# A change to a kernel

A Trainium2 kernel in raw Bass. Each change is traced through the code before it is run; then its result is given, and at the end why.

## The inputs

The reference program's inputs, by name, type and shape:

~~~text
x: float32 [3125, 256]
src: int32 [50000]
dst: int32 [50000]
edge_weight: float32 [50000]
L0_gnn_weight: float32 [256, 256]
L0_ffn_gate_w: float32 [256, 16]
L0_ffn_gate_b: float32 [16]
L0_ffn_w1: float32 [16, 256, 512]
L0_ffn_b1: float32 [16, 512]
L0_ffn_w2: float32 [16, 512, 256]
L0_ffn_b2: float32 [16, 256]
L0_ffn_gamma: float32 [256]
L0_ffn_beta: float32 [256]
L1_gnn_weight: float32 [512, 256]
L1_gnn_bias: float32 [256]
L1_ffn_Wg: float32 [256, 8]
L1_ffn_bg: float32 [8]
L1_ffn_W1: float32 [8, 256, 512]
L1_ffn_b1: float32 [8, 512]
L1_ffn_W2: float32 [8, 512, 256]
L1_ffn_b2: float32 [8, 256]
L2_gnn_Wq: float32 [2, 256, 256]
L2_gnn_Wk: float32 [2, 256, 256]
L2_gnn_Wv: float32 [2, 256, 256]
L2_gnn_Wo: float32 [2, 256, 256]
L2_gnn_ln_g: float32 [2, 256]
L2_gnn_ln_b: float32 [2, 256]
L2_gnn_w1: float32 [256, 1024]
L2_gnn_b1: float32 [1024]
L2_gnn_w2: float32 [1024, 256]
L2_gnn_b2: float32 [256]
L2_ffn_gate_w: float32 [256, 8]
L2_ffn_gate_b: float32 [8]
L2_ffn_W1: float32 [8, 256, 512]
L2_ffn_b1: float32 [8, 512]
L2_ffn_W2: float32 [8, 512, 256]
L2_ffn_b2: float32 [8, 256]
L3_gnn_W_in: float32 [256, 256]
L3_gnn_b_in: float32 [256]
L3_gnn_W1: float32 [3, 256, 256]
L3_gnn_b1: float32 [3, 256]
L3_gnn_g1: float32 [3, 256]
L3_gnn_be1: float32 [3, 256]
L3_gnn_W2: float32 [3, 256, 256]
L3_gnn_b2: float32 [3, 256]
L3_gnn_g_out: float32 [3, 256]
L3_gnn_b_out: float32 [3, 256]
L3_ffn_router_w: float32 [32, 256]
L3_ffn_router_b: float32 [32]
L3_ffn_W1: float32 [32, 256, 64]
L3_ffn_b1: float32 [32, 64]
L3_ffn_W2: float32 [32, 64, 256]
L3_ffn_b2: float32 [32, 256]
~~~

## The kernel

This version passes the check below. Parts that the changes do not touch are left out, as marked.

~~~python
import concourse.bass as bass
from concourse import mybir
from contextlib import ExitStack, contextmanager
FP = mybir.dt.float32
BF = mybir.dt.bfloat16
I32 = mybir.dt.int32
U32 = mybir.dt.uint32
ALU = mybir.AluOpType
ACT = mybir.ActivationFunctionType
AX = mybir.AxisListType
P = 128
D = 256
# ... lines 13 to 15 left out
NPAD = NT * P
# ... lines 17 to 26 left out
CHUNKS = -(-((P * COLS + NT * (P - 1)) // P) // EU) * EU
# ... lines 28 to 34 left out
HEADS = 8
# ... lines 36 to 43 left out
GS = 4
# ... lines 45 to 48 left out
def steps(eng, n, unroll, lag, step):
    for i in range(unroll):
        step(i, i, 0)
    if n // unroll > 1:
        with eng.Fori(1, n // unroll) as k:
            for j in range(unroll):
                step(unroll * k + j, j, k)
    for i in range(n // unroll * unroll, n + lag):
        step(i, i % unroll, i // unroll)
# ... lines 58 to 72 left out
    def sem(self, name):
        self.sems.append(self.nc.alloc_semaphore(f"{name}_{self.nc.next_id()}"))
        return self.sems[-1]
    def sb(self, name, shape, dt=FP):
        return self.stack.enter_context(self.nc.sbuf_tensor(f"{name}_{self.nc.next_id()}", shape, dt))
# ... lines 78 to 80 left out
        st = Stage(nc, stack)
# ... lines 82 to 108 left out
class Core:
    def __init__(self, nc, st):
# ... lines 111 to 114 left out
        self.before = st.sb("before", [P, P])
        self.banks = st.stack.enter_context(nc.psum_tensor("banks", [P, 8 * 512], FP))
        self.ps = [self.banks[:, i * 512:(i + 1) * 512] for i in range(8)]
        self.table = nc.dram_tensor("table", (NPAD, D), FP, kind="Internal").ap()
# ... lines 119 to 123 left out
        self.parked = nc.dram_tensor("parked", (P, NT * D), FP, kind="Internal").ap()
# ... lines 125 to 130 left out
def tile_rows(table, t):
    return table[bass.ds(t * P, P), :]
def make_constants(nc, K):
    with stage(nc) as st:
        ii = st.sb("ii", [P, PIECES], I32)
        made, ready, chain = st.sem("made"), st.sem("ready"), st.sem("chain")
        with nc.Block() as block:
            @block.gpsimd
            def _(pool):
# ... lines 140 to 145 left out
                nc.gpsimd.affine_select(out=K.before[:, :], in_=K.ones[:, :], compare_op=ALU.is_ge, fill=0.0,
# ... lines 147 to 185 left out
def count_products(nc, K, bufs, parts, bins):
    rc = bufs[2]
    nc.tensor.matmul(K.ps[0][:, 0:bins], K.ones[0:parts, :], rc[:, :], start=True, stop=True)
    return nc.tensor.matmul(K.ps[1][0:parts, 0:bins], K.before[0:parts, 0:parts], rc[:, :], start=True, stop=True)
def bin_starts(nc, K, dve, link, total, cols, bufs, rows, counted):
# ... lines 191 to 196 left out
    V.tensor_tensor(rc[:, 1:bins], G[:, 1:bins], G[:, 0:bins - 1], ALU.subtract).then_inc(rows, 1)
# ... lines 198 to 219 left out
def place(nc, K, total, picks, parts, bins, cols, slots, chunk_bin):
    with stage(nc) as st:
# ... lines 222 to 230 left out
        chain, rows, counted = st.sem("chain"), st.sem("rows_counted"), st.sem("all_counted")
        compared = [st.sem("compared"), st.sem("binned")]
        with nc.Block() as block:
            @block.tensor
            def _(pe):
                pe.wait_ge(rows, 1)
# ... lines 237 to 239 left out
            def _(dve):
                link = linker(dve, chain)
                V = nc.vector
                bin_starts(nc, K, dve, link, total, cols, st_bufs, rows, counted)
# ... lines 244 to 257 left out
class Scatter:
    def __init__(self, nc, st, table, row, pay):
        self.nc, self.table, self.row, self.pay, self.words = nc, table, row, pay, table.shape[1]
        self.landed = [st.sem(f"landed{h}") for h in range(4)]
        self.next, self.sent = 0, [0] * 4
    def columns(self, pool, count, ready=None):
        W = self.words
        for n in range(count):
# ... lines 266 to 273 left out
            self.nc.gpsimd.indirect_dma_start(self.table, bass.IndirectOffsetOnAxis(ap=self.row[:, c:c + 1], axis=0),
# ... lines 275 to 330 left out
class Digits:
# ... lines 332 to 336 left out
    def fill(self, nc, K, link):
        V, L, J = nc.vector, self.L, self.J
        three = lambda x: x[:, :].rearrange("p (j l) -> p j l", l=L)
        V.tensor_scalar(self.late[:, :, :], K.before[:, :].unsqueeze(1).broadcast_to([P, 4, P]), -1.0, None, ALU.add)
        V.tensor_copy(three(self.less), K.before[:, 0:L].unsqueeze(1).broadcast_to([P, J, L]))
        link(V.tensor_reduce(self.one[:, :], K.ident[:, :].rearrange("p (j l) -> p l j", l=L), AX.X, ALU.add))
        link(V.tensor_copy(three(self.same), self.one[:, :].unsqueeze(1).broadcast_to([P, J, L])))
        link(V.tensor_tensor(three(self.prior), three(self.same), three(K.before)[:, :, 0:1].broadcast_to([P, J, L]),
# ... lines 345 to 400 left out
def rank(nc, K, digits, low, high, N, starts, row, slots, beside):
# ... lines 402 to 410 left out
    with stage(nc) as st:
# ... lines 412 to 457 left out
        with stage(nc) as st2:
# ... lines 459 to 463 left out
            chain, rows, totalled, begun, cut, evened, steps_done = (
                st2.sem(x) for x in ("chain", "rows", "totalled", "begun", "cut", "evened", "steps_done"))
            with nc.Block() as block:
# ... lines 467 to 470 left out
                def _(pe):
                    pe.wait_ge(rows, 1)
# ... lines 473 to 477 left out
                def _(dve):
# ... lines 479 to 483 left out
                    V.tensor_tensor(rc[:, 1:N], S_end[:, 1:N], S_end[:, 0:N - 1], ALU.subtract).then_inc(rows, 1)
# ... lines 485 to 513 left out
        with stage(nc) as st3:
# ... lines 515 to 519 left out
            turned, copied, paired, masked, muted, looked, picked, reduced, chain, ready = (
                st3.sem(x) for x in ("turned", "copied", "paired", "masked", "muted", "looked", "picked", "reduced", "chain",
# ... lines 522 to 525 left out
            with nc.Block() as block:
# ... lines 527 to 530 left out
                def _(pe):
                    for i in range(UNITS + 2):
                        if i < UNITS:
# ... lines 534 to 539 left out
                            last.then_inc(turned, 1)
# ... lines 541 to 568 left out
                def _(act):
                    def step(i, j, k):
                        if runs(i, UNITS):
                            act.wait_ge(turned, i + 1)
                            wait_count(act, looked, i - 3)
                            nc.scalar.activation(loT[:, j, :], K.ps[j % 2][:, 0:half], ACT.Copy).then_inc(copied, 1)
                        if runs(i - 1, UNITS):
                            jj = (j - 1) % 2
                            act.wait_ge(paired, i)
                            wait_count(act, looked, i - 2)
                            nc.scalar.activation(twin[:, jj, 0:half], K.ps[2 + 2 * jj][:, 0:half], ACT.Relu)\
                                .then_inc(masked, 1)
                    steps(act, UNITS, 4, 1, step)
                @block.vector
                def _(dve):
                    link = linker(dve, chain)
                    V = nc.vector
                    for i in range(UNITS + 3):
                        if 0 <= i - 1 < UNITS:
# ... lines 588 to 590 left out
                            V.tensor_tensor(twin[:, c % 2, half:2 * half].rearrange("p (b e) -> p b e", e=P),
                                            K.ps[3 + 2 * (c % 2)][:, 0:half].rearrange("p (b e) -> p b e", e=P),
                                            K.before[:, :].unsqueeze(1).broadcast_to([P, UB, P]), ALU.mult).then_inc(muted, 1)
# ... lines 594 to 659 left out
def number_chunks(nc, K, ends, beside):
    with stage(nc) as st:
        flat, past = st.sb("flat", [NT, NT + 1]), st.sb("past", [NT, CHUNKS])
        fresh, nth = st.sb("fresh", [1, CHUNKS + 1]), st.sb("nth", [1, CHUNKS + 1])
        third_i = st.sb("third_i", [1, CHUNKS + 1], I32)
        third, turn_of, other = (st.sb(x, [1, CHUNKS + 1]) for x in ("third", "turn_of", "other"))
        to = Chunks(st)
        chain, numbered, kept = st.sem("chain"), st.sem("numbered"), st.sem("kept")
        compared = [st.sem("compared"), st.sem("binned")]
        with nc.Block() as block:
# ... lines 670 to 681 left out
            def _(dve):
                link = linker(dve, chain)
                def of_group(buf, at):
                    return buf[:, at:at + CHUNKS].rearrange("p (g c) -> p g c", c=GS)
                link(nc.vector.memset(fresh[:, :], 1.0))
                chunk_bins(nc, K, dve, link, ends, flat, past, compared, nth[:, 0:CHUNKS])
                link(nc.vector.tensor_copy(to.bin, of_group(nth, 0)))
                link(nc.vector.tensor_tensor(fresh[:, 1:CHUNKS], nth[:, 1:CHUNKS], nth[:, 0:CHUNKS - 1], ALU.not_equal))
                link(nc.vector.tensor_tensor_scan(nth[:, :], fresh[:, :], fresh[:, :], 0.0, ALU.add, ALU.max))
                link(nc.vector.tensor_scalar(third_i[:, :], nth[:, :], 171.0, None, ALU.mult))
                link(nc.vector.tensor_scalar(third_i[:, :], third_i[:, :], 9, None, ALU.logical_shift_right))
                link(nc.vector.tensor_copy(third[:, :], third_i[:, :]))
                link(nc.vector.scalar_tensor_tensor(turn_of[:, :], third[:, :], -float(SUMS), nth[:, :], ALU.mult, ALU.add))
# ... lines 695 to 711 left out
def load_keys(nc, K, src, dst, weight, of_bin, of_node, bins, nodes, digits):
    with stage(nc) as st:
# ... lines 714 to 719 left out
        with nc.Block() as block:
            @block.sync
            def _(sp):
# ... lines 723 to 726 left out
                for n, (table, _) in enumerate(tables):
                    sp.dma_start(table.rearrange("(p s) w -> p (s w)", p=P), blank[n][:, :]).then_inc(filled, 16)
# ... lines 729 to 736 left out
            def _(dve):
# ... lines 738 to 759 left out
                for rows, words in ((bins, (parts[2], parts[3], wf)), (nodes, (raw[0], parts[3], raw[1]))):
                    pay3 = rows.pay[:, :].rearrange("p (c w) -> p c w", w=3)
# ... lines 762 to 769 left out
def read_table(nc, table, out, chunk_table=None, chunks=None):
    with stage(nc) as st:
        back = st.sem("back")
        with nc.Block() as block:
            @block.sync
            def _(sp):
                sp.dma_start(out, table.rearrange("(p s) w -> p (s w)", p=P)).then_inc(back, 16)
# ... lines 777 to 794 left out
def build_adjacency(nc, K):
    QUADS = PIECES // 4
    RQ = 3
    HELD = 2 * NT
    with stage(nc) as st:
# ... lines 800 to 814 left out
        with nc.Block() as block:
            @block.vector
            def _(dve):
                nc.vector.memset(zeros[:, :], 0.0)
                nc.vector.memset(K.banks[:, :], 0.0).then_inc(cleared, 1)
                def step(i, j, k):
                    wait_count(dve, summed, 4 * (i - RQ + 1) + 1 if not isinstance(i, int) or i >= RQ else 0)
                    nc.vector.tensor_tensor(lanes[:, j, :, :], K.iota[:, 0:P].unsqueeze(1).broadcast_to([P, 4, P]),
                                            pay3[:, bass.ds(4 * i, 4), 1].unsqueeze(2).broadcast_to([P, 4, P]), ALU.is_equal)
                    for q in range(4):
                        last = nc.vector.tensor_scalar(spans[:, j, q, :], K.iota[:, 0:SPAN_S],
                                                       pay[:, bass.ds(12 * i + 3 * q, 1)],
                                                       pay[:, bass.ds(12 * i + 3 * q + 2, 1)], ALU.is_equal, ALU.mult)
                    last.then_inc(placed, 1)
                steps(dve, QUADS, RQ, 0, step)
            @block.tensor
            def _(pe):
                pe.sem_inc(summed, 1)
                pe.wait_ge(cleared, 1)
                def step(i, j, k):
                    _, marks = nc.values_load_multi_w_load_instructions(
                        K.piece_bin[0:1, bass.ds(4 * i, 4)], [mybir.EngineType.PE], min_val=1, max_val=BINS,
                        skip_runtime_bounds_check_because="number_pieces writes at least one and at most BINS")
                    pe.wait_ge(placed, i + 1)
                    for q, v in enumerate(marks):
                        pe.wait_ge(evacuated, v & 511)
                        nc.tensor.matmul(K.banks[:, bass.ds((v % 16) * SPAN_S, SPAN_S)], lanes[:, j, q, :], spans[:, j, q, :],
                                         start=False, stop=True, skip_group_check=True).then_inc(summed, 1)
                steps(pe, QUADS, RQ, 0, step)
# ... lines 844 to 878 left out
class Ring:
    R, SLICE = 5, 5
    def __init__(self, nc, K, st):
        self.K, self.slices, self.groups = K, NT // self.SLICE, -(-NS // 2)
        self.buffer = st.sb("ring", [P, self.R, 2, self.SLICE * SPAN_S])
        self.loaded = [st.sem(f"loaded{j}") for j in range(self.R)]
        self.passes = 0
    def fetch(self, queue, n):
        g, s = divmod(n, self.slices)
        strips = min(2, NS - 2 * g)
        queue.dma_start(self.buffer[:, n % self.R, 0:strips, :],
                        self.K.adjacency[2 * g:2 * g + strips, :, s * self.SLICE * SPAN_S:(s + 1) * self.SLICE * SPAN_S]
                        .rearrange("m p f -> p m f")).then_inc(self.loaded[n % self.R], 16)
    def ahead(self, queue):
        for n in range(self.R):
            self.fetch(queue, n)
    def landed(self, pe, n):
        per_pass = self.groups * self.slices // self.R
        pe.wait_ge(self.loaded[n % self.R], 16 * (self.passes * per_pass + n // self.R + 1))
def spmm(nc, K, x, out, ring, beside=None):
    R, SLICE, GROUPS, slices = ring.R, ring.SLICE, ring.groups, ring.slices
    with stage(nc) as st:
# ... lines 901 to 903 left out
        with nc.Block() as block:
# ... lines 905 to 909 left out
            def _(sp):
                for n in range(R, GROUPS * slices):
                    sp.wait_ge(used, n - R + 1)
                    ring.fetch(sp, n)
            @block.tensor
            def _(pe):
                for g in range(GROUPS):
# ... lines 917 to 920 left out
                    for s in range(slices):
                        n = g * slices + s
                        ring.landed(pe, n)
                        for q in range(SLICE):
                            t = s * SLICE + q
                            for o in range(KD):
                                last = nc.tensor.matmul(
                                    K.ps[2 * (g % 2) + o][:, 0:wd], x[:, t * D + o * P:t * D + (o + 1) * P],
                                    ring.buffer[:, n % R, 0:wd // cols, q * SPAN_S:q * SPAN_S + cols],
# ... lines 930 to 948 left out
def layer_norm(nc, K, src, dst, affine=None, residual=False, beside=None, ahead=None, landed=None):
    with stage(nc) as st:
# ... lines 951 to 958 left out
        with nc.Block() as block:
# ... lines 960 to 977 left out
            def _(dve):
# ... lines 979 to 981 left out
                steps(dve, NT, 5, 0, statistics)
# ... lines 983 to 1010 left out
                steps(dve, NT, 5, last_op, normalise)
def dense(nc, K, sources, weights, bias, outs, norm=None, ahead=None, beside=None):
    width = sum(o[0] for o in outs)
    nsrc = len(sources)
    tables = [o for o in outs if o[1] in ("table", "both")]
    with stage(nc) as st:
# ... lines 1017 to 1024 left out
        staged, turned, copied, summed, written = (st.sem(n) for n in ("staged", "turned", "copied", "summed", "written"))
# ... lines 1026 to 1035 left out
        with nc.Block() as block:
# ... lines 1037 to 1043 left out
            def _(sp):
# ... lines 1045 to 1053 left out
                def step(t, j4, k):
                    j = j4 % 2
                    sp.wait_ge(written, t + 1)
                    for n, (wd, kind, target, _f) in enumerate(tables):
                        tab, src = (target, ring[:, j, n, 0:wd]) if kind == "table" else (target[1], tile_of(target[0], t, wd))
                        sp.dma_start(tile_rows(tab, t), src).then_inc(stored[j], 16)
                if norm and normed_table is not None:
# ... lines 1061 to 1063 left out
                    steps(sp, NT, 4, 0, keep_rows)
                    sp.wait_ge(kept, 16 * NT)
                if tables:
                    steps(sp, NT, 4, 0, step)
# ... lines 1068 to 1070 left out
            def _(act):
# ... lines 1072 to 1077 left out
                def step(i, j4, k):
                    j = j4 % 2
                    if runs(i, NT):
                        wait_count(act, turned, i - 1)
                        for s, src in enumerate(sources):
                            if norm:
                                last = nc.scalar.activation(raw[:, j, :], tile_of(src, i), ACT.Identity,
                                                            bias=offset[:, bass.ds(i, 1)], scale=rstd[:, bass.ds(i, 1)])
                            else:
                                last = nc.scalar.activation(raw[:, j, s * D:(s + 1) * D], tile_of(src, i), ACT.Copy)
                        last.then_inc(staged, 1)
                    if runs(i - 1, NT):
                        act.wait_ge(turned, i)
                        wait_count(act, summed, i - 2)
                        nc.scalar.activation(xT[:, 1 - j, :], K.ps[1 - j][:, 0:nsrc * D], ACT.Copy).then_inc(copied, 1)
                steps(act, NT, 4, 1, step)
            @block.tensor
            def _(pe):
                def step(i, j4, k):
                    j = j4 % 2
                    if runs(i, NT):
                        pe.wait_ge(staged, i + 1)
                        wait_count(pe, copied, i - 1)
                        for s in range(nsrc * KD):
                            last = nc.tensor.transpose(K.ps[j][:, s * P:(s + 1) * P], raw[:, j, s * P:(s + 1) * P],
                                                       K.ident[:, :])
                        last.then_inc(turned, 1)
                    if runs(i - 1, NT):
                        if isinstance(i, int) and i == 1:
                            pe.wait_ge(loaded, loads)
                        pe.wait_ge(copied, i)
                        wait_count(pe, written, i - 2)
                        at = 0
                        for g, o in enumerate(outs):
                            bank = K.ps[2 + 3 * (1 - j) + g][:, 0:o[0]]
                            for s in range(nsrc * KD):
                                last = nc.tensor.matmul(bank, xT[:, 1 - j, s * P:(s + 1) * P], w[:, s, at:at + o[0]],
                                                        start=(s == 0), stop=(s == nsrc * KD - 1))
                            at += o[0]
                        last.then_inc(summed, 1)
                steps(pe, NT, 4, 1, step)
            @block.vector
            def _(dve):
                if norm:
# ... lines 1122 to 1125 left out
                    steps(dve, NT, 5, 0, statistics)
# ... lines 1127 to 1137 left out
                def step(t, j4, k):
                    j = j4 % 2
                    if norm and goal is not None:
                        nc.vector.tensor_scalar(tile_of(goal, t), tile_of(sources[0], t), mv[:, bass.ds(2 * t, 1)],
                                                rstd[:, bass.ds(t, 1)], ALU.subtract, ALU.mult).then_inc(normed, 1)
                    if b is not None and adds:
                        at = 0
                        for wd, kind, target, _f in outs:
                            if kind == "add":
                                nc.vector.tensor_tensor(tile_of(target, t), tile_of(target, t), b[:, at:at + wd],
                                                        ALU.add).then_inc(biased, 1)
                            at += wd
                        dve.wait_ge(biased, adds * t + adds)
                    dve.wait_ge(summed, t + 1)
                    if any(o[1] == "table" for o in outs):
                        wait_count(dve, stored[j], 16 * len(tables) * (2 * k + j4 // 2))
                    n = at = 0
                    for g, (wd, kind, target, factor) in enumerate(outs):
                        bank = K.ps[2 + 3 * j + g][:, 0:wd]
                        if kind == "add":
                            last = nc.vector.tensor_tensor(tile_of(target, t), tile_of(target, t), bank, ALU.add)
                        else:
                            to = ring[:, j, n, 0:wd] if kind == "table" else tile_of(target if kind == "sb" else target[0], t, wd)
                            if b is not None:
                                last = nc.vector.tensor_tensor(to, bank, b[:, at:at + wd], ALU.add)
                            elif factor is None:
                                last = nc.vector.tensor_copy(to, bank)
                            else:
                                last = nc.vector.tensor_scalar(to, bank, factor, None, ALU.mult)
                        n += kind in ("table", "both")
                        at += wd
                    last.then_inc(written, 1)
                steps(dve, NT, 4, 0, step)
def project(nc, K, turned, weights, bias, own, beside):
    parts = KD * len(weights)
    with stage(nc) as st:
# ... lines 1174 to 1178 left out
        with nc.Block() as block:
# ... lines 1180 to 1190 left out
            def _(pe):
# ... lines 1192 to 1201 left out
                for t in range(NT):
# ... lines 1203 to 1207 left out
                    for s in range(KD):
                        last = nc.tensor.matmul(bank, turned[:, s * NPAD + t * P:s * NPAD + (t + 1) * P],
# ... lines 1210 to 1239 left out
        self.experts, self.hid, _ = w2.shape
        self.hm = min(P, self.hid)
        self.nc, self.second = st.nc, st.sb("second", [P, self.experts * (self.hid // self.hm) * D])
        self.w2 = w2
        self.whole = st.sem("whole")
    def clear(self):
        if self.hm < P:
            self.nc.gpsimd.memset(self.second[self.hm:P, :], 0.0)
    def fetch(self, act):
        act.dma_start(self.second[0:self.hm, :].rearrange("p (n d) -> p n d", d=D),
                      self.w2.rearrange("e (c p) d -> p (e c) d", p=self.hm)).then_inc(self.whole, 16)
def routed_ffn(nc, K, r, w1, b1, w2, b2, func, ahead):
    experts, _, hid = w1.shape
    hm = min(P, hid)
    nh = hid // hm
    wide = nh * P
    n = r.chunks
    R = 4
    LAG = 5
    with stage(nc) as st:
        b1T = st.sb("b1T", [P, experts * nh])
        w1r = st.sb("w1r", [P, R, KD, wide])
        bias2 = st.sb("bias2", [P, experts * D])
        rows = st.sb("rows", [P, R, D])
        xT = st.sb("xT", [P, 2, D])
        hT = st.sb("hT", [P, 2, nh * P])
        yr = K.spare[0][:, 0:R * D].rearrange("p (r d) -> p r d", d=D)
        fetched = [st.sem(f"fetched{j}") for j in range(R)]
        gathered = [st.sem(f"gathered{j}") for j in range(R)]
        stored = [st.sem(f"stored{j}") for j in range(R)]
        spread, cleared = st.sem("spread"), st.sem("cleared")
        biased, turned, copied, hidden, acted, summed, written = (
            st.sem(x) for x in ("biased", "turned", "copied", "hidden", "acted", "summed", "written"))
        w1v = w1.rearrange("e (k p) h -> p e k h", p=P)
        with nc.Block() as block:
            @block.sync
            def _(sp):
                sp.wait_ge(cleared, 1)
                def step(i, j, k):
                    if runs(i, n):
                        e = sp.value_load(r.bin[0:1, bass.ds(i, 1)], min_val=0, max_val=experts - 1)
                        wait_count(sp, summed, i - R + 1)
                        sp.dma_start(w1r[:, j, :, 0:hid], w1v[:, bass.ds(e, 1), :, :].rearrange("p e k h -> p (e k) h")).then_inc(fetched[j], 16)
                steps(sp, n, R, 0, step)
            @block.gpsimd
            def _(pool):
                for i in range(n + LAG):
                    if i < n:
                        if i >= R:
                            pool.wait_ge(turned, i - R + 1)
                        nc.gpsimd.indirect_dma_start(rows[:, i % R, :], None, K.table,
                                                     bass.IndirectOffsetOnAxis(ap=r.idx[:, i:i + 1], axis=0))\
                            .then_inc(gathered[i % R], 16)
                    if i >= LAG:
                        c = i - LAG
                        pool.wait_ge(written, c + 1)
                        nc.gpsimd.indirect_dma_start(K.home_rows, bass.IndirectOffsetOnAxis(ap=r.home[:, c:c + 1], axis=0),
                                                     yr[:, c % R, :], None).then_inc(stored[c % R], 16)
                for j in range(R):
                    pool.wait_ge(stored[j], 16 * ((n + R - 1 - j) // R))
            @block.tensor
            def _(pe):
                def step(i, j, k):
                    if runs(i, n):
                        pe.wait_ge(gathered[j], 16 * k + 16)
                        wait_count(pe, copied, i - 1)
                        for s in range(KD):
                            last = nc.tensor.transpose(K.ps[j % 2][:, s * P:(s + 1) * P], rows[:, j, s * P:(s + 1) * P],
                                                       K.ident[:, :])
                        last.then_inc(turned, 1)
                    if runs(i - 1, n):
                        c = i - 1
                        jj = (j - 1) % R
                        pe.wait_ge(copied, c + 1)
                        pe.wait_ge(fetched[jj], 16 * ((k if j else k - 1) + 1))
                        wait_count(pe, acted, c - 1)
                        for h in range(nh):
                            for s in range(KD):
                                last = nc.tensor.matmul(K.ps[2 + jj % 2][:, h * P:(h + 1) * P],
                                                        w1r[:, jj, s, h * P:(h + 1) * P],
                                                        xT[:, jj % 2, s * P:(s + 1) * P],
                                                        start=(s == 0), stop=(s == KD - 1))
                        last.then_inc(hidden, 1)
                    if runs(i - 2, n):
                        c = i - 2
                        jj = (j - 2) % R
                        e = pe.value_load(r.bin[0:1, bass.ds(c, 1)], min_val=0, max_val=experts - 1)
                        if isinstance(c, int) and c == 0:
                            pe.wait_ge(ahead.whole, 16)
                        pe.wait_ge(acted, c + 1)
                        wait_count(pe, written, c - 1)
                        bank = K.ps[4 + jj % 2][:, 0:D]
                        for h in range(nh):
                            last = nc.tensor.matmul(bank, hT[:, jj % 2, h * P:(h + 1) * P], ahead.second[:, bass.ds(e * (nh * D) + h * D, D)],
                                                    start=(h == 0), stop=(h == nh - 1))
                        last.then_inc(summed, 1)
                steps(pe, n, R, 2, step)
            @block.scalar
            def _(act):
                act.wait_ge(cleared, 1)
                act.dma_start(b1T[0:hm, :], b1.rearrange("e (c p) -> p (e c)", p=hm)).then_inc(biased, 16)
                act.dma_start(bias2[:, :], b2.rearrange("e d -> (e d)").partition_broadcast(P)).then_inc(spread, 16)
                act.wait_ge(biased, 16)
                def step(i, j, k):
                    e = act.value_load(r.bin[0:1, bass.ds(i, 1)], min_val=0, max_val=experts - 1)
                    act.wait_ge(hidden, i + 1)
                    wait_count(act, summed, i - 1)
                    for h in range(nh):
                        last = nc.scalar.activation(hT[:, j % 2, h * P:(h + 1) * P],
                                                    K.ps[2 + j % 2][:, h * P:(h + 1) * P], func,
                                                    bias=b1T[:, bass.ds(e * nh + h, 1)])
                    last.then_inc(acted, 1)
                steps(act, n, R, 0, step)
            @block.vector
            def _(dve):
# ... lines 1355 to 1359 left out
                def step(i, j8, k):
                    j = j8 % R
                    if runs(i, n):
                        dve.wait_ge(turned, i + 1)
                        wait_count(dve, hidden, i - 1)
                        nc.vector.tensor_copy(xT[:, j % 2, :], K.ps[j % 2][:, 0:D]).then_inc(copied, 1)
                    if runs(i - 2, n):
                        jj = (j - 2) % R
                        e = dve.value_load(r.bin[0:1, bass.ds(i - 2, 1)], min_val=0, max_val=experts - 1)
                        if isinstance(i, int) and i == 2:
                            dve.wait_ge(spread, 16)
                        dve.wait_ge(summed, i - 1)
                        wait_count(dve, stored[jj], 16 * (2 * k + (j8 - 2) // R))
                        nc.vector.tensor_tensor(yr[:, jj, :], K.ps[4 + jj % 2][:, 0:D], bias2[:, bass.ds(e * D, D)],
                                                ALU.add).then_inc(written, 1)
                steps(dve, n, 2 * R, 2, step)
def combine(nc, K, picks, weights, first, dst, relu=False, beside=None):
    G = 5
    with stage(nc) as st:
        rows = st.sb("rows", [P, 2 * picks, G, D])
        loaded = [st.sem(f"loaded{j}") for j in range(2)]
        added = st.sem("added")
        with nc.Block() as block:
# ... lines 1383 to 1387 left out
            def _(sp):
                for g in range(NT // G):
                    if g >= 2:
                        sp.wait_ge(added, picks * G * (g - 1))
                    for p in range(picks):
                        at = 1 + p * NPAD + g * G * P
                        sp.dma_start(rows[:, g % 2 * picks + p, :, :],
# ... lines 1395 to 1397 left out
            def _(dve):
                for t in range(NT):
# ... lines 1400 to 1402 left out
                    for p in range(picks):
                        row = rows[:, g % 2 * picks + p, t % G, :]
# ... lines 1405 to 1415 left out
def route(nc, K, r, gate, experts, picks, mode, ahead, beside):
    gate_w, gate_b = gate
    with stage(nc) as big:
# ... lines 1419 to 1425 left out
        dense(nc, K, [K.x], [[gate_w]], gate_b, [(experts, "sb", logits, None)], norm=(K.xn, K.table), ahead=ahead, beside=beside)
# ... lines 1427 to 1490 left out
def moe(nc, K, gate, w1, b1, w2, b2, picks, mode, func, relu_out=False, after=None, beside=(None, None, None)):
# ... lines 1492 to 1502 left out
def one_hot(nc, edges, K, hot, i):
    at = edges.pay[:, bass.ds(i * (3 * GS), 3 * GS)].rearrange("p (c w) -> p c w", w=3)[:, :, 1]
    return nc.vector.tensor_tensor(hot, K.iota[:, 0:P].unsqueeze(1).broadcast_to([P, GS, P]),
                                   at.unsqueeze(2).broadcast_to([P, GS, P]), ALU.is_equal)
LAG = 9
HOTS = 11
MSGS = 2
HELD = 7
LENT = 3
SLOTS = HELD + LENT
def attention(nc, K, edges, G, q, acc):
    S = CHUNKS // GS
    GW = BLOCKS // GS
    B = BLOCKS
    W = WIDE
    SUM_BANKS = 7 * 512
    with stage(nc) as st:
        held = st.sb("held", [P, HELD, GS, 2 * D])
        lent = K.xn[:, 0:LENT * GS * 2 * D].rearrange("p (j c d) -> p j c d", j=LENT, c=GS)
        hot = st.sb("hot", [P, HOTS, GS, P])
        hotT = st.sb("hotT", [P, 2, GS * P])
        msg = [buf[:, 0:GS * W].rearrange("p (q d) -> p q d", d=DH + 1) for buf in K.spare]
        scores = st.sb("scores", [P, 2, P])
        weights = st.sb("weights", [P, 2, P])
        peak = K.xn[:, LENT * GS * 2 * D:LENT * GS * 2 * D + 2 * P]
        over = st.sb("over", [P, P])
        ends = K.spare[0][:, GS * W:GS * W + 2 * B].rearrange("p (w b) -> p w b", w=2)
        into = st.sb("into", [P, 2])
        before = st.sb("before", [HEADS, 2 * B + 1])
        after = st.sb("after", [HEADS, B + 1])
# ... lines 1533 to 1539 left out
        gathered = [st.sem(f"gathered{j}") for j in range(SLOTS)]
        parked, fetched = st.sem("parked"), st.sem("fetched")
        onehot, turned, copied, queried, halved, product, scored = (
            st.sem(x) for x in ("onehot", "turned", "copied", "queried", "halved", "product", "scored"))
# ... lines 1544 to 1550 left out
        def rows(i):
            j = i % SLOTS
            return held[:, j, :, :] if j < HELD else lent[:, j - HELD, :, :]
        def full(i):
            v = (i - 1) // GW - 1
            return v if (i - 1) % GW == 0 and 0 <= v < WAVES else None
        def load(engine, where, most):
            _, values = nc.values_load_multi_w_load_instructions(
                where, [engine], min_val=0, max_val=most,
                skip_runtime_bounds_check_because="number_chunks writes tiles that there are and starts of banks of sums")
            return values
        with nc.Block() as block:
            @block.gpsimd
            def _(pool):
                for i in range(S):
                    if i == HELD:
                        pool.wait_ge(parked, 16)
                    if i >= SLOTS:
                        pool.wait_ge(weighed, i - SLOTS + 1)
                    for n in range(GS):
                        k = GS * i + n
                        nc.gpsimd.indirect_dma_start(rows(i)[:, n, :], None, K.pairs,
                                                     bass.IndirectOffsetOnAxis(ap=edges.idx[:, k:k + 1], axis=0))\
                            .then_inc(gathered[i % SLOTS], 16)
            @block.sync
            def _(sp):
                sp.dma_start(K.parked_norm, K.xn[:, :]).then_inc(parked, 16)
                sp.wait_ge(weighed, max(i for i in range(S) if i % SLOTS >= HELD) + 1)
                sp.dma_start(K.xn[:, :], K.parked_norm).then_inc(fetched, 16)
                sp.wait_ge(fetched, 16)
            @block.vector
            def _(dve):
                V = nc.vector
                link = linker(dve, chain)
                def place(i):
                    if i >= HOTS:
                        dve.wait_ge(summed, GS * (i - HOTS + 1))
                    one_hot(nc, edges, K, hot[:, i % HOTS, :, :], i).then_inc(onehot, 1)
                def multiply(c):
                    dve.wait_ge(queried, c + 1)
                    dve.wait_ge(gathered[c % SLOTS], 16 * GS * (c // SLOTS + 1))
                    for hh in range(2):
                        keys = rows(c)[:, 2 * hh:2 * hh + 2, 0:D]
                        V.tensor_tensor(keys, queries(c, hh)[:, 0:2 * D].rearrange("p (c d) -> p c d", d=D), keys,
                                        ALU.mult).then_inc(product if hh else halved, 1)
                def score(c):
                    v, at = c // GW, c % GW * GS * HEADS
# ... lines 1598 to 1601 left out
                    V.tensor_reduce(scores[:, v % 2, at:at + GS * HEADS].rearrange("p (c h) -> p c h", c=GS),
                                    rows(c)[:, :, 0:D].rearrange("p c (h d) -> p c h d", d=DH), AX.X, ALU.add).then_inc(scored, 1)
                def weigh(g):
                    v, at = g // GW, g % GW * GS * HEADS
                    if g >= MSGS:
                        dve.wait_ge(summed, GS * (g - MSGS + 1))
                    dve.wait_ge(weighted, v + 1)
                    V.tensor_tensor(msg[g % MSGS][:, :, 0:DH].rearrange("p (c h) d -> p c h d", c=GS),
                                    rows(g)[:, :, D:2 * D].rearrange("p c (h d) -> p c h d", d=DH),
                                    weights[:, v % 2, at:at + GS * HEADS].rearrange("p (c h) -> p c h", c=GS)
                                    .unsqueeze(3).broadcast_to([P, GS, HEADS, DH]),
# ... lines 1613 to 1622 left out
                def carry(v):
                    a, at = v * B, v % 2 * B
                    if v and at == 0:
                        link(V.tensor_copy(before[:, 0:1], before[:, 2 * B:2 * B + 1]))
                    dve.wait_ge(moved, v + 1)
                    V.tensor_tensor_scan(before[:, at + 1:at + B + 1], G.through_f[:, a:a + B], small[:, 0:B],
                                         before[:, at:at + 1], ALU.add, ALU.max)
                    link(V.tensor_tensor_scan(after[:, 0:B][:, ::-1], G.through_r[:, a:a + B][:, ::-1],
                                              small[:, B:2 * B][:, ::-1], -BIG, ALU.add, ALU.max))
                    V.tensor_tensor(past[:, 0, :], before[:, at:at + B], G.joint[:, a:a + B], ALU.add)
                    if v:
                        V.tensor_scalar(risen[:, :], after[:, 0:1], before[:, at:at + 1], before[:, at:at + 1], ALU.max,
# ... lines 1635 to 1661 left out
                V.memset(before[:, 0:1], -BIG)
# ... lines 1663 to 1666 left out
                for i in range(S + LAG):
# ... lines 1668 to 1676 left out
                    if i + 1 < S:
                        if i >= 1:
                            dve.wait_ge(turned, i)
# ... lines 1680 to 1684 left out
                    if 0 <= i + 1 - LAG < S:
                        weigh(i + 1 - LAG)
# ... lines 1687 to 1691 left out
            def _(pe):
# ... lines 1693 to 1704 left out
                def value(g, n, starts):
                    k = GS * g + n
# ... lines 1707 to 1717 left out
                for i in range(S + LAG):
                    one, two, three = (full(i - n) for n in range(1, 4))
                    g = i - LAG
# ... lines 1721 to 1748 left out
                    if i < S:
# ... lines 1750 to 1752 left out
                        for n in range(GS):
                            last = nc.tensor.transpose(turns[:, n * P:(n + 1) * P], hot[:, i % HOTS, n, :], K.ident[:, :])
                        last.then_inc(turned, 1)
# ... lines 1756 to 1770 left out
            def _(act):
                def slot(g):
                    v, at = g // GW, g % GW * GS * HEADS
                    if g >= MSGS:
                        act.wait_ge(summed, GS * (g - MSGS + 1))
                    act.wait_ge(weighted, v + 1)
                    nc.scalar.activation(msg[g % MSGS][:, :, DH], weights[:, v % 2, at:at + GS * HEADS],
# ... lines 1778 to 1787 left out
                for i in range(S + LAG):
                    two, three = full(i - 2), full(i - 3)
                    g = i - LAG
# ... lines 1791 to 1793 left out
                    if g >= 0:
                        keep(GS * g, to[0], ends_in[0])
# ... lines 1796 to 1801 left out
                    if g >= 0:
                        keep(GS * g + 1, to[1], ends_in[1])
                    if i < S:
                        act.wait_ge(turned, i + 1)
# ... lines 1806 to 1811 left out
                    if g >= 0:
                        for n in range(2, GS):
                            keep(GS * g + n, to[n], ends_in[n])
# ... lines 1815 to 1819 left out
def turn(nc, K, src, dst):
    groups = [range(g, min(g + 4, WAVES)) for g in range(0, WAVES, 4)]
    with stage(nc) as st:
        turned = st.sem("turned")
        with nc.Block() as block:
            @block.tensor
            def _(pe):
                for g, group in enumerate(groups):
# ... lines 1828 to 1830 left out
                    last.then_inc(turned, 1)
            def copies(parity, wait, copy):
                for g, group in enumerate(groups):
                    if g % 2 == parity:
                        wait(turned, g + 1)
# ... lines 1836 to 1855 left out
def find_segments(nc, K, edges, G):
    B = BLOCKS
# ... lines 1858 to 1910 left out
def node_mlp(nc, K, src, w1, b1, w2, b2):
    hid = w1.shape[1]
    nh = hid // P
# ... lines 1914 to 1916 left out
    with stage(nc) as st:
        w1s = st.sb("w1s", [P, KD, hid])
        w2s = st.sb("w2s", [P, nh, D])
        b1T = st.sb("b1T", [P, nh])
# ... lines 1921 to 1925 left out
        fetched, raised, kept = st.sem("fetched"), st.sem("raised"), st.sem("kept")
        loaded, staged, biased, turned, copied, hidden, acted, summed, added = (
            st.sem(x) for x in ("loaded", "staged", "biased", "turned", "copied", "hidden", "acted", "summed", "added"))
        with nc.Block() as block:
            @block.sync
            def _(sp):
# ... lines 1932 to 1935 left out
                for t in range(NT):
                    sp.dma_start(squares[:, t, :], diagonal(t)).then_inc(fetched, 16)
# ... lines 1938 to 1942 left out
            def _(pool):
                pool.wait_ge(fetched, 16 * NT)
# ... lines 1945 to 1947 left out
            def _(act):
                act.wait_ge(loaded, 64)
                def step(i, j, k):
                    act.wait_ge(hidden, i + 1)
                    wait_count(act, summed, i - 1)
                    for h in range(nh):
                        last = nc.scalar.activation(hT[:, j, h * P:(h + 1) * P],
                                                    K.ps[2 + 2 * j + h // 4][:, h % 4 * P:(h % 4 + 1) * P], ACT.Relu,
                                                    bias=b1T[:, h:h + 1])
                    last.then_inc(acted, 1)
                steps(act, NT, 2, 0, step)
            @block.tensor
            def _(pe):
                pe.wait_ge(loaded, 64)
                def step(i, j4, k):
                    j = j4 % 2
                    if runs(i, NT):
                        pe.wait_ge(staged, i + 1)
                        wait_count(pe, copied, i)
                        for s in range(KD):
                            last = nc.tensor.transpose(K.ps[0][:, s * P:(s + 1) * P], raw[:, j, s * P:(s + 1) * P],
                                                       K.ident[:, :])
                        last.then_inc(turned, 1)
                    if runs(i - 1, NT):
                        c, jj = i - 1, 1 - j
                        pe.wait_ge(copied, c + 1)
                        wait_count(pe, acted, c - 1)
                        for h in range(nh):
                            for s in range(KD):
                                last = nc.tensor.matmul(K.ps[2 + 2 * jj + h // 4][:, h % 4 * P:(h % 4 + 1) * P],
                                                        w1s[:, s, h * P:(h + 1) * P], xT[:, jj, s * P:(s + 1) * P],
                                                        start=(s == 0), stop=(s == KD - 1))
                        last.then_inc(hidden, 1)
                    if runs(i - 2, NT):
                        c, jj = i - 2, j
                        pe.wait_ge(acted, c + 1)
                        wait_count(pe, added, c - 1)
                        bank = K.ps[6 + jj][:, 0:D]
                        for h in range(nh):
                            last = nc.tensor.matmul(bank, hT[:, jj, h * P:(h + 1) * P], w2s[:, h, :], start=(h == 0),
                                                    stop=(h == nh - 1))
                        last.then_inc(summed, 1)
                steps(pe, NT, 4, 2, step)
            @block.vector
            def _(dve):
                def step(i, j4, k):
                    j = j4 % 2
                    if runs(i, NT):
                        wait_count(dve, turned, i - 1)
                        nc.vector.tensor_copy(raw[:, j, :], tile_of(src, i)).then_inc(staged, 1)
                        if isinstance(i, int) and i == 0:
                            dve.wait_ge(loaded, 64)
                        nc.vector.tensor_tensor(tile_of(K.x, i), tile_of(K.x, i), b2s[:, :], ALU.add).then_inc(biased, 1)
                    if runs(i - 1, NT):
                        dve.wait_ge(turned, i)
                        wait_count(dve, hidden, i - 2)
                        nc.vector.tensor_copy(xT[:, 1 - j, :], K.ps[0][:, 0:D]).then_inc(copied, 1)
                    if runs(i - 3, NT):
                        dve.wait_ge(biased, i - 2)
                        dve.wait_ge(summed, i - 2)
                        nc.vector.tensor_tensor(tile_of(K.x, i - 3), tile_of(K.x, i - 3), K.ps[6 + (1 - j)][:, 0:D],
                                                ALU.add).then_inc(added, 1)
                steps(dve, NT, 4, 3, step)
# ... lines 2011 to 2101 left out
def batch_norm_relu_to_nodes(nc, K, F, src, h, ahead):
    with stage(nc) as st:
        raw = st.sb("raw", [P, 2, KD, 512])
        normed, turned, written = (st.sem(x) for x in ("normed", "turned", "written"))
        def tiles(g):
            return range(4 * g, min(4 * g + 4, NT))
        with nc.Block() as block:
# ... lines 2109 to 2113 left out
            def _(act):
                for g in range(FEATURE_GROUPS):
                    if g >= 2:
                        act.wait_ge(turned, tiles(g - 2)[-1] + 1)
# ... lines 2118 to 2123 left out
            def _(pe):
                for g in range(FEATURE_GROUPS):
                    pe.wait_ge(normed, g + 1)
                    for t in tiles(g):
# ... lines 2128 to 2132 left out
                        last.then_inc(turned, 1)
            @block.vector
            def _(dve):
                for t in range(NT):
                    dve.wait_ge(turned, t + 1)
# ... lines 2138 to 2149 left out
        spmm(nc, K, K.xn, K.agg, ring, beside=beside[0])
# ... lines 2151 to 2154 left out
        layer_norm(nc, K, K.x, K.xn, ahead=ring.ahead)
        spmm(nc, K, K.xn, K.agg, ring, beside=beside[1])
    project(nc, K, K.agg, [A["L1_gnn_weight"][0:D, :], A["L1_gnn_weight"][D:2 * D, :]], A["L1_gnn_bias"], K.xn, beside[2])
def layer2_gnn(nc, K, A):
    q = K.agg
    acc = K.room
    with stage(nc) as st:
# ... lines 2162 to 2164 left out
        G = Segments(st)
        find_segments(nc, K, by_dst, G)
        fetched = st.sem("fetched")
        acc4 = acc[:, :].rearrange("p (t h w) -> p t h w", h=HEADS, w=DH + 1)
        agg4 = K.agg[:, :].rearrange("p (t h d) -> p t h d", t=NT, h=HEADS)
        def fetch(sp):
            sp.dma_start(K.x, K.parked).then_inc(fetched, 16)
        def landed(sp):
            sp.wait_ge(fetched, 16)
        for l in range(2):
            dense(nc, K, [K.xn if l else K.x], [[A["L2_gnn_Wq"][l], A["L2_gnn_Wk"][l], A["L2_gnn_Wv"][l]]], None,
                  [(D, "sb", q, float(DH) ** -0.5), (2 * D, "table", K.pairs, None)],
# ... lines 2177 to 2204 left out
def build(nc, A, out, upto=99):
    with stage(nc) as st:
        st.stack.enter_context(nc.allow_non_contiguous_dma(reason="short rows of biases and of the L3 router"))
        K = Core(nc, st)
# ... lines 2209 to 2212 left out
        K.spare = [bins.pay, nodes.pay]
        K.room = st.sb("x", [P, NT * WIDE])
        K.x = K.room[:, 0:NT * D]
        K.xn, K.agg = (st.sb(n, [P, NT * D]) for n in ("xn", "agg"))
        load_nodes(nc, K, A["x"], lambda pool: of_bins.columns(pool, SHARES[6]))
        layer_norm(nc, K, K.x, K.xn, beside=of_bins.finish)
# ... lines 2219 to 2255 left out
~~~

## The check

Each version is built for the chip and then run in the instruction-level simulator with its race detector on. The run must end, and the outputs must be finite and agree with the reference within bounds. A version can fail by a data race, a semaphore race, a deadlock, NaN or inf, wrong values, a read of memory that it has not written, or a refusal by the build. The simulator fills memory that was never written with NaN and refuses most reads of bytes that still belong to an earlier tile.

## Change 1, to the kernel above

~~~diff
--- before.py
+++ after.py
@@ -1569,6 +1569,9 @@
                         pool.wait_ge(weighed, i - SLOTS + 1)
                     for n in range(GS):
                         k = GS * i + n
+                        if k >= 2:
+                            before, nth = (i, n - 2) if n >= 2 else (i - 1, n + 2)
+                            pool.wait_ge(gathered[before % SLOTS], 16 * GS * (before // SLOTS) + 16 * (nth + 1))
                         nc.gpsimd.indirect_dma_start(rows(i)[:, n, :], None, K.pairs,
                                                      bass.IndirectOffsetOnAxis(ap=edges.idx[:, k:k + 1], axis=0))\
                             .then_inc(gathered[i % SLOTS], 16)
~~~

### Trace

1. The diff has one hunk, in `attention`, gpsimd block, inside the loop over `n`. For `k >= 2` it computes `before, nth`, the gather two issues earlier, and adds `pool.wait_ge(gathered[before % SLOTS], 16 * GS * (before // SLOTS) + 16 * (nth + 1))` ahead of the indirect gather. It touches the semaphores `gathered[0..9]` (SLOTS = HELD + LENT = 10, GS = 4), the Python name `before`, and no buffer, bank or shape.

2. Names. Does the new `before` damage the SBUF tensor `before = st.sb("before", [HEADS, 2 * B + 1])`? The assignment sits inside `def _(pool)`, so it makes a local of that function. `carry` and `V.memset(before[:, 0:1], -BIG)` are inside `_(dve)` and still close over the tensor. The pool function reads `before` only after assigning it, under the same `if`. `nth` is local as well. This closes.

3. Which gather is named? i = 0: n = 2 gives (0, 0), value 16; n = 3 gives (0, 1), value 32. i = 1: n = 0 gives (0, 2), value 48 on `gathered[0]`; n = 1 gives (0, 3), value 64; n = 2 gives (1, 0), value 16 on `gathered[1]`. A middle trip, i = 10: n = 0 gives (9, 2), `gathered[9]` >= 48; n = 2 gives (10, 0), `gathered[0]` >= 64 + 16 = 80. At i = 20, n = 3, the wait is `gathered[0]` >= 128 + 32 = 160. For the last trip, i = S - 1, n = 3, the formula names (S - 1, 1) in the same way. The arithmetic picks the intended slot and base each time.

4. Could a wait be unreachable? Each value is at most the sum of increments from gathers already issued: at i = 0, n = 2, two gathers were issued on `gathered[0]`, 32 in all against 16 wanted. The other waits ahead of them, `pool.wait_ge(parked, 16)` and `pool.wait_ge(weighed, i - SLOTS + 1)`, are unaltered, and the gathers waited for need nothing later from the pool. No cycle arises.

5. Is the wait met only by the increments that it is meant to see? At i = 0, n = 2 the queue holds gather 0 and gather 1, both with `.then_inc(gathered[i % SLOTS], 16)` on `gathered[0]`. No wait stands between their issues, since k = 0 and k = 1 skip the new lines. So when `pool.wait_ge(gathered[0], 16)` runs, both may be in flight. The 16 can come from gather 0, from gather 1, or from a mix of the two.

6. Does being on one gpsimd queue order them? The Trainium skill on DMA queues, rings and completion order says that data descriptors carry no barrier and the SDMA engines finish independently. Its passage on why a DMA increments by 16 gives exactly this shape: with two DMAs in flight on one semaphore, a wait for the first one's share can pass on the other's early engine completions, and it asks for one semaphore per in-flight slot. Nothing printed closes the question for gather 0 against gather 1.

7. The same test on the other trips. i = 0, n = 3: `gathered[0]` >= 32 with gathers 0, 1 and 2 issued. Up to 48 can arrive, so gather 2 can stand in for a missing share. i = 1, n = 0: 48 is wanted with four issued, 64 possible, again ambiguous. i = 1, n = 1: 64 is the full count of the slot, and nothing more is issued on it before the slot's next use, so that one wait is exact. Three of every four new waits ask for an intermediate count.

8. What does a premature pass cost in data? The guarded gather writes `rows(i)[:, n, :]`, distinct from the bytes of the earlier gathers, so no buffer is overwritten early. The consumer still uses `dve.wait_ge(gathered[c % SLOTS], 16 * GS * (c // SLOTS + 1))`, a full count over all four gathers. With slot reuse held by `weighed`, no later gather on that slot can add to it first. No wrong value or data race follows; the fault is in the semaphore itself.

9. The neighbouring code, for contrast. The printed multi-DMA waits ask for totals: `sp.wait_ge(kept, 16 * NT)`, `pool.wait_ge(fetched, 16 * NT)`, and `stored[j]` in `dense` at multiples of `16 * len(tables)`. The full-count wait in `multiply` belongs to the same family. The new partial counts do not.

10. Weighing. Deadlock, names, bounds and data contents all close. What remains is a wait that either of two unordered in-flight DMAs can meet, first at i = 0, n = 2 on `gathered[0]` >= 16, and it stands on every schedule since nothing separates gathers 0 and 1. The forecast is a semaphore race at that wait. The doubt left is whether the race detector treats gathers of one queue as ordered.

Verdict before the run: it fails with a semaphore race (chance of passing: 11 in 100).

### Result

The version failed with a semaphore race.

~~~text
SemaphoreRace: Pool (I-22097) waits for semaphore $109 gathered0_22046 >= 16, which can be met by Pool (I-22091) (incremented it to 16) and also by Pool (I-22094) (incremented it to 32): on hardware the wait may pass after either.
~~~

## Trying a fix

Steps 5 and 7 found it: `gathered0` >= 16 is the wait at i = 0, n = 2; I-22091 and I-22094 are gathers 0 and 1. One cure is to let each semaphore hold one unfinished gather: every slot gets one per parity of `n`, with the count in `multiply` split likewise.

~~~diff
--- before.py
+++ after.py
@@ -1538,5 +1538,5 @@
         flat, spans, scale = misc[:, 0:P], misc[:, P:P + 2 * B], misc[:, P + 2 * B:P + 2 * B + HEADS]
         small = misc[0:HEADS, P + 2 * B + HEADS:P + 4 * B + HEADS]
-        gathered = [st.sem(f"gathered{j}") for j in range(SLOTS)]
+        gathered = [st.sem(f"gathered{j}") for j in range(2 * SLOTS)]
         parked, fetched = st.sem("parked"), st.sem("fetched")
         onehot, turned, copied, queried, halved, product, scored = (
@@ -1572,8 +1572,9 @@
                         if k >= 2:
                             before, nth = (i, n - 2) if n >= 2 else (i - 1, n + 2)
-                            pool.wait_ge(gathered[before % SLOTS], 16 * GS * (before // SLOTS) + 16 * (nth + 1))
+                            pool.wait_ge(gathered[2 * (before % SLOTS) + nth % 2],
+                                         8 * GS * (before // SLOTS) + 16 * (nth // 2 + 1))
                         nc.gpsimd.indirect_dma_start(rows(i)[:, n, :], None, K.pairs,
                                                      bass.IndirectOffsetOnAxis(ap=edges.idx[:, k:k + 1], axis=0))\
-                            .then_inc(gathered[i % SLOTS], 16)
+                            .then_inc(gathered[2 * (i % SLOTS) + n % 2], 16)
             @block.sync
             def _(sp):
@@ -1592,5 +1593,6 @@
                 def multiply(c):
                     dve.wait_ge(queried, c + 1)
-                    dve.wait_ge(gathered[c % SLOTS], 16 * GS * (c // SLOTS + 1))
+                    for half in range(2):
+                        dve.wait_ge(gathered[2 * (c % SLOTS) + half], 8 * GS * (c // SLOTS + 1))
                     for hh in range(2):
                         keys = rows(c)[:, 2 * hh:2 * hh + 2, 0:D]
~~~

Gathers n and n + 2 now share a semaphore, and the second is issued only after the wait for the first, so each intermediate count has one source. `multiply` waits for 32 per use on both, and reuse of a slot still follows `weighed`. Ten more semaphores are needed, and a left-out wait on `gathered` with the old index or count would stall. `multiply` is likely the only consumer that waits on it, so a pass is expected. Chance of passing: 88 in 100.

The patched version passed the check.

The run confirms the patch: at each added wait only the awaited gather can still be unfinished on its semaphore, so the fault is cured and the limit of two gathers in flight is kept. It costs ten more semaphores and a second wait in `multiply`, and adds no order beyond what the change asked for. The try guessed that no left-out line waits on `gathered`; the pass bears that out. The patched version was not run on a chip.

## Why change 1 failed

The deciding rule is in the message and in the Trainium skill on DMA: engines finish independently, so with two DMAs in flight on one semaphore an intermediate count does not tell which landed. Before the change nothing printed asked for a part of a slot's count: `multiply` took the full 64 per use, which all four gathers must supply.

On a chip the wait could pass before gather 0 has landed, so the intended pacing would be lost. No data hangs on it: each gather writes its own `rows(i)[:, n, :]`, and `multiply` waits for the full `16 * GS * (c // SLOTS + 1)`. By the printed code only the checker objects; a chip run was not run.

The trace in hindsight. The forecast was right, by the true cause. Step 5 decided it, and step 6 supplied the rule. Recounted, the values 16, 32, 48 and 64 of steps 3 and 7 hold, as do 80 at i = 10, n = 2 and 160 at i = 20, n = 3; three of four waits in steady state are partial.

Step 8's slot-reuse argument rests partly on the increment of `weighed`, which is left out. The result settles the doubt in step 10: at this wait the checker does not take the increments of two gathers of one queue on one semaphore as ordered. The patched version passed with the pacing kept, so the fault lay in the shared count and not in the limit on gathers in flight.

To carry over. When a wait is added on a semaphore that several in-flight DMAs increment, check that every increment that its value does not count is ordered after the wait, or after the increments that it does count. The full total of all that can have been issued by then meets this; a partial count with no such order can be met by a later DMA.
